# Start-up reordering: W1 loads paced and put first, tile 0's product begun during the first transposes, W2 loads moved to the Activation queue

A Trainium2 kernel in raw Bass, reviewed for correctness before it was run.

## The reference

~~~python
import numpy as np
import jax
import jax.numpy as jnp
def _softmax(x, axis=-1):
    return jax.nn.softmax(x, axis=axis)
def _gelu(x):
    return jax.nn.gelu(x, approximate=True)
def _silu(x):
    return jax.nn.silu(x)
def _sigmoid(x):
    return jax.nn.sigmoid(x)
def _layernorm(x, axis=-1, eps=1e-05):
    m = jnp.mean(x, axis=axis, keepdims=True)
    v = jnp.var(x, axis=axis, keepdims=True)
    return (x - m) / jnp.sqrt(v + eps)
def _scatter_add(tgt, idx, src, axis=0):
    return tgt.at[idx].add(src)
def _segment_sum(src, seg, n):
    return jax.ops.segment_sum(src, seg, n)
kernel_name = 'mk_rec_standalone_d1_rec_r8_0d7084'
def setup_inputs(seed: int=0):
    np.random.seed(seed)
    _w = jnp.asarray
    def _rec_inputs():
        import jax
        import jax.numpy as jnp
        _rk = jax.random.key(seed)
        r_conts = jax.random.uniform(jax.random.fold_in(_rk, 1), (2048, 13), jnp.float32, 0.0, 1)
        r_cates = jnp.stack([jax.random.randint(jax.random.fold_in(jax.random.fold_in(_rk, 2), 0), (2048,), 2, 12500, jnp.int32), jax.random.randint(jax.random.fold_in(jax.random.fold_in(_rk, 2), 1), (2048,), 1, 99999, jnp.int32), jax.random.randint(jax.random.fold_in(jax.random.fold_in(_rk, 2), 2), (2048,), 0, 12500, jnp.int32), jax.random.randint(jax.random.fold_in(jax.random.fold_in(_rk, 2), 3), (2048,), 5, 12500, jnp.int32), jax.random.randint(jax.random.fold_in(jax.random.fold_in(_rk, 2), 4), (2048,), 20, 99993, jnp.int32), jax.random.randint(jax.random.fold_in(jax.random.fold_in(_rk, 2), 5), (2048,), 0, 99993, jnp.int32), jax.random.randint(jax.random.fold_in(jax.random.fold_in(_rk, 2), 6), (2048,), 2, 99999, jnp.int32), jax.random.randint(jax.random.fold_in(jax.random.fold_in(_rk, 2), 7), (2048,), 2, 99995, jnp.int32), jax.random.randint(jax.random.fold_in(jax.random.fold_in(_rk, 2), 8), (2048,), 0, 99999, jnp.int32), jax.random.randint(jax.random.fold_in(jax.random.fold_in(_rk, 2), 9), (2048,), 2, 99986, jnp.int32), jax.random.randint(jax.random.fold_in(jax.random.fold_in(_rk, 2), 10), (2048,), 4, 99999, jnp.int32), jax.random.randint(jax.random.fold_in(jax.random.fold_in(_rk, 2), 11), (2048,), 15, 99999, jnp.int32), jax.random.randint(jax.random.fold_in(jax.random.fold_in(_rk, 2), 12), (2048,), 0, 99989, jnp.int32), jax.random.randint(jax.random.fold_in(jax.random.fold_in(_rk, 2), 13), (2048,), 5, 99990, jnp.int32), jax.random.randint(jax.random.fold_in(jax.random.fold_in(_rk, 2), 14), (2048,), 2, 99996, jnp.int32), jax.random.randint(jax.random.fold_in(jax.random.fold_in(_rk, 2), 15), (2048,), 3, 99994, jnp.int32), jax.random.randint(jax.random.fold_in(jax.random.fold_in(_rk, 2), 16), (2048,), 0, 99998, jnp.int32), jax.random.randint(jax.random.fold_in(jax.random.fold_in(_rk, 2), 17), (2048,), 13, 99998, jnp.int32), jax.random.randint(jax.random.fold_in(jax.random.fold_in(_rk, 2), 18), (2048,), 10, 12498, jnp.int32), jax.random.randint(jax.random.fold_in(jax.random.fold_in(_rk, 2), 19), (2048,), 0, 99999, jnp.int32), jax.random.randint(jax.random.fold_in(jax.random.fold_in(_rk, 2), 20), (2048,), 0, 99995, jnp.int32), jax.random.randint(jax.random.fold_in(jax.random.fold_in(_rk, 2), 21), (2048,), 1, 99998, jnp.int32), jax.random.randint(jax.random.fold_in(jax.random.fold_in(_rk, 2), 22), (2048,), 1, 99997, jnp.int32), jax.random.randint(jax.random.fold_in(jax.random.fold_in(_rk, 2), 23), (2048,), 2, 99989, jnp.int32), jax.random.randint(jax.random.fold_in(jax.random.fold_in(_rk, 2), 24), (2048,), 6, 12500, jnp.int32), jax.random.randint(jax.random.fold_in(jax.random.fold_in(_rk, 2), 25), (2048,), 2, 99995, jnp.int32)], axis=1)
        return (r_conts, r_cates)
    r_conts, r_cates = _rec_inputs()
    def _L0_rec_setup():
        import jax, jax.numpy as jnp
        import numpy as np
        CONT_FIELD = 13
        CATE_FIELD = 26
        VOCAB = 12500
        EMB_DIM = 64
        HIDDEN = [1024, 1024]
        B = 2048
        N_FIELDS = CONT_FIELD + CATE_FIELD
        COMB = N_FIELDS * (N_FIELDS - 1) // 2
        FIRST = EMB_DIM * N_FIELDS + COMB
        _ROWS, _COLS = np.triu_indices(N_FIELDS, k=1)
        ROWS = jnp.asarray(_ROWS)
        COLS = jnp.asarray(_COLS)
        def _layernorm(x, g, b, eps=1e-05):
            mu = jnp.mean(x, axis=-1, keepdims=True)
            var = jnp.mean((x - mu) ** 2, axis=-1, keepdims=True)
            return (x - mu) * jax.lax.rsqrt(var + eps) * g + b
        key = jax.random.key(seed)
        ks = jax.random.split(key, 12)
        a = np.square(3.0 / (CATE_FIELD * EMB_DIM))
        inp = {'conts': jax.random.uniform(ks[0], (B, CONT_FIELD), dtype=jnp.float32), 'cates': jax.random.randint(ks[1], (B, CATE_FIELD), 0, VOCAB), 'combs': jax.random.normal(ks[2], (B, COMB), dtype=jnp.float32), 'emb_table': jax.random.uniform(ks[3], (VOCAB, EMB_DIM), minval=-a, maxval=a, dtype=jnp.float32), 'W1': jax.random.normal(ks[4], (FIRST, HIDDEN[0]), dtype=jnp.float32) * (6.0 / (FIRST + HIDDEN[0])) ** 0.5, 'b1': jnp.zeros((HIDDEN[0],), jnp.float32), 'ln1_g': jnp.ones((HIDDEN[0],), jnp.float32), 'ln1_b': jnp.zeros((HIDDEN[0],), jnp.float32), 'W2': jax.random.normal(ks[5], (HIDDEN[0], HIDDEN[1]), dtype=jnp.float32) * (6.0 / (HIDDEN[0] + HIDDEN[1])) ** 0.5, 'b2': jnp.zeros((HIDDEN[1],), jnp.float32), 'ln2_g': jnp.ones((HIDDEN[1],), jnp.float32), 'ln2_b': jnp.zeros((HIDDEN[1],), jnp.float32), 'Wout': jax.random.normal(ks[6], (HIDDEN[1], 1), dtype=jnp.float32) * (6.0 / (HIDDEN[1] + 1)) ** 0.5, 'bout': jnp.zeros((1,), jnp.float32)}
        return inp
    _L0_rec_all = _L0_rec_setup()
    _L0_rec_in = {k: v for k, v in _L0_rec_all.items() if k in ('combs', 'emb_table', 'W1', 'b1', 'ln1_g', 'ln1_b', 'W2', 'b2', 'ln2_g', 'ln2_b', 'Wout', 'bout')}
    del _L0_rec_all
    return {'r_conts': r_conts, 'r_cates': r_cates, 'L0_rec_combs': _L0_rec_in['combs'], 'L0_rec_emb_table': _L0_rec_in['emb_table'], 'L0_rec_W1': _L0_rec_in['W1'], 'L0_rec_b1': _L0_rec_in['b1'], 'L0_rec_ln1_g': _L0_rec_in['ln1_g'], 'L0_rec_ln1_b': _L0_rec_in['ln1_b'], 'L0_rec_W2': _L0_rec_in['W2'], 'L0_rec_b2': _L0_rec_in['b2'], 'L0_rec_ln2_g': _L0_rec_in['ln2_g'], 'L0_rec_ln2_b': _L0_rec_in['ln2_b'], 'L0_rec_Wout': _L0_rec_in['Wout'], 'L0_rec_bout': _L0_rec_in['bout']}
def reference(r_conts, r_cates, L0_rec_combs, L0_rec_emb_table, L0_rec_W1, L0_rec_b1, L0_rec_ln1_g, L0_rec_ln1_b, L0_rec_W2, L0_rec_b2, L0_rec_ln2_g, L0_rec_ln2_b, L0_rec_Wout, L0_rec_bout):
    import jax
    import jax.numpy as jnp
    def _L0_rec_ref(conts, cates, combs, emb_table, W1, b1, ln1_g, ln1_b, W2, b2, ln2_g, ln2_b, Wout, bout):
        import jax, jax.numpy as jnp
        import numpy as np
        CONT_FIELD = 13
        CATE_FIELD = 26
        VOCAB = 12500
        EMB_DIM = 64
        HIDDEN = [1024, 1024]
        B = 2048
        N_FIELDS = CONT_FIELD + CATE_FIELD
        COMB = N_FIELDS * (N_FIELDS - 1) // 2
        FIRST = EMB_DIM * N_FIELDS + COMB
        _ROWS, _COLS = np.triu_indices(N_FIELDS, k=1)
        ROWS = jnp.asarray(_ROWS)
        COLS = jnp.asarray(_COLS)
        def _layernorm(x, g, b, eps=1e-05):
            mu = jnp.mean(x, axis=-1, keepdims=True)
            var = jnp.mean((x - mu) ** 2, axis=-1, keepdims=True)
            return (x - mu) * jax.lax.rsqrt(var + eps) * g + b
        cont_emb = emb_table[:CONT_FIELD][None, :, :] * conts[:, :, None]
        cate_emb = emb_table[cates]
        cc = jnp.concatenate([cont_emb, cate_emb], axis=1)
        gram = jnp.einsum('bfd,bgd->bfg', cc, cc)
        pairs = gram[:, ROWS, COLS]
        X = jnp.concatenate([cont_emb.reshape(cc.shape[0], -1), cate_emb.reshape(cc.shape[0], -1), pairs], axis=1)
        X = jax.nn.relu(_layernorm(X @ W1 + b1, ln1_g, ln1_b))
        X = jax.nn.relu(_layernorm(X @ W2 + b2, ln2_g, ln2_b))
        logit = jax.nn.sigmoid(X @ Wout + bout)
        return logit
    y = _L0_rec_ref(r_conts, r_cates, L0_rec_combs, L0_rec_emb_table, L0_rec_W1, L0_rec_b1, L0_rec_ln1_g, L0_rec_ln1_b, L0_rec_W2, L0_rec_b2, L0_rec_ln2_g, L0_rec_ln2_b, L0_rec_Wout, L0_rec_bout)
    return y
_drawn_inputs = setup_inputs
def setup_inputs(seed=0):
    import zlib
    import numpy as np
    out = dict(_drawn_inputs(seed))
    spreads = {'L0_rec_b1': (0.0, 0.1),
     'L0_rec_ln1_g': (1.0, 0.6),
     'L0_rec_ln1_b': (0.0, 2.0),
     'L0_rec_b2': (0.0, 0.589),
     'L0_rec_ln2_g': (1.0, 0.2),
     'L0_rec_ln2_b': (0.0, 0.35)}
    factors = {'r_conts': 64.0, 'L0_rec_emb_table': 64.0, 'L0_rec_W1': 64.0}
    for name, (base, spread) in spreads.items():
        noise = np.random.default_rng([zlib.crc32(name.encode()), seed]).standard_normal(out[name].shape)
        drawn = base * np.exp(spread * noise) if base else spread * noise
        out[name] = jnp.asarray(drawn.astype(out[name].dtype))
    for name, factor in factors.items():
        out[name] = (out[name] * factor).astype(out[name].dtype)
    return out
~~~

## The kernel before

This version passed the check below.

Parts that the change does not touch are left out, as marked.

~~~python
from contextlib import ExitStack
import numpy as np
import concourse.bass as bass
from concourse import mybir
F32 = mybir.dt.float32
F32R = mybir.dt.float32r
I32 = mybir.dt.int32
U32 = mybir.dt.uint32
ALU = mybir.AluOpType
ACT = mybir.ActivationFunctionType
P = 128
BATCH = 2048
TILES = BATCH // P
CONT = 13
CATE = 26
FIELDS = CONT + CATE
DIM = 64
VOCAB = 12500
HID = 1024
HALF = HID // 2
EPS = 1e-5
PAIR_ROW0 = FIELDS * DIM
EK = CATE * DIM // P
CC = CONT * CATE
NN = CONT * (CONT - 1) // 2
PACKED = CC + NN + CONT + 1
FT = 3
PART = PACKED - FT * P
V_AT = PART - 1 - CONT
DIAG = 25
DIAGS = 13
SHARED = PART + 3 * DIAG
WHOLE = 5 * DIAG
WIN = P + 2 * CONT + P - 2
FAC_AT = CC % P
FAC = FAC_AT + NN + CONT + 1
FK = 6
KT = EK + FK
K2 = HID // P
GROUPS = ((0, 4), (4, 7), (7, 10), (10, 13))
NG = len(GROUPS)
QUAD = 32
FILLS = 16
PER_FILL = 2
G_ROW = CATE * QUAD
G_WRAP = (CATE * CATE - 1) * QUAD
G_AGAIN = DIAGS - 1
G_PITCH = (CATE + DIAGS) * G_ROW
V_TILES = (CONT + 1) // 2
FIRST_K = ((0, 1, 2), (3, 4, 5, 6), (7, 8, 9), (10, 11, 12))
def field_of(f):
    return 2 * f if f < EK else 2 * (f - EK) + 1
def pair_row(i, j):
    i, j = min(i, j), max(i, j)
    return PAIR_ROW0 + i * FIELDS - i * (i + 1) // 2 + (j - i - 1)
def feature_rows():
    rows = np.zeros((P, FK), np.int32)
    packed = [pair_row(i, CONT + g) for g in range(CATE) for i in range(CONT)]
    packed += [pair_row(i, (i + k) % CONT) for k in range(1, CONT // 2 + 1) for i in range(CONT)]
    packed += [0] * (CONT + 1)
    for c, r in enumerate(packed):
        rows[c % P, c // P] = r
    for k in range(1, DIAGS + 1):
        for f in range(DIAG):
            a, b = (f, f + k) if f + k < CATE else (f + 1, f + k - CATE)
            slot, at = diag_place(k)
            rows[at + f, slot] = pair_row(CONT + field_of(a), CONT + field_of(b))
# ... lines 68 to 74 left out
def build(nc, conts, cates, emb, W1, b1, g1, be1, W2, b2, g2, be2, Wout, bout, rows, out):
    h1_dram = nc.dram_tensor("h1_scratch", (P, TILES, HID), F32, kind="Internal").ap()
    dots_dram = nc.dram_tensor("dots_scratch", (4, G_PITCH), F32, kind="Internal").ap()
    with ExitStack() as both:
        def sb(name, shape, dt=F32, ctx=both):
            return ctx.enter_context(nc.sbuf_tensor(name, shape, dt))
        def sem(name):
            return both.enter_context(nc.semaphore(name))
        raw = ExitStack()
        raw_hi = [sb(f"raw_hi{k}", [P, HID], F32, raw) for k in range(KT)]
        raw_lo = [sb(f"raw_lo{k}", [P, HID], F32, raw) for k in range(KT)]
        raw.close()
        w1_hi = sb("w1_hi", [P, KT, HID], F32R)
        w1_lo = sb("w1_lo", [P, KT, HID], F32R)
        x_both = sb("x_both", [P, 2, 32, P], F32R)
        x_hi, x_lo = x_both[:, 0, :, :], x_both[:, 1, :, :]
        xb = sb("xb", [P, CATE * DIM])
        dots = sb("dots", [4 * CATE, 4, CATE, QUAD])
        feats = sb("feats", [P, PACKED])
# ... lines 94 to 102 left out
        eT = sb("eT", [P, CONT])
        vbd = sb("vbd", [P, V_TILES, CONT])
        win_hi = sb("win_hi", [P, WIN], F32R)
        win_lo = sb("win_lo", [P, WIN], F32R)
# ... lines 107 to 132 left out
        def pb(name):
            return both.enter_context(nc.psum_tensor(name, [P, 2, HALF], F32))
# ... lines 135 to 175 left out
        acc_ready = sem("acc_ready")
        w1_free = sem("w1_free")
        ln = sem("ln")
        sqrt_done = sem("sqrt_done")
        norm_act = sem("norm_act")
        norm_dve = sem("norm_dve")
        h1_out = sem("h1_out")
        w2_in = [sem(f"w2_in{k}") for k in range(K2)]
        w2_hi_done = sem("w2_hi_done")
        w2_done = sem("w2_done")
        g1_in = sem("g1_in")
# ... lines 187 to 201 left out
        LN_STEPS = 8
        def at(x):
            return slice(x, x + 1) if isinstance(x, int) else bass.ds(x, 1)
        block = both.enter_context(nc.Block())
        def stands_alone(eng):
            eng.sem_inc(passed, 1)
        def rows_of(k):
            return P if k < EK + FT else SHARED if k == EK + FT else WHOLE
        def gram_part(q, part):
            bank = (gr, tr)[q // 2 % 2][0:4 * CATE, q % 2, 0:PER_FILL * 8 * CATE]
            return bank.rearrange("p (c h g t) -> p h t g c", c=PER_FILL, h=2, g=CATE)[:, part]
        def v_rows(n):
            m = min(P, CONT * DIM - n * P)
            return raw_hi[EK + n][0:m, :] if n < FK else h1_row[0:m, :]
        @block.sync
        def _(sp):
            sp.dma_start(e13[:, 0, :], emb[0:CONT, :]).then_inc(e13_in, 16)
            sp.dma_start(e13[:, 1, :], emb[0:CONT, :]).then_inc(e13_in, 16)
            for n in range(V_TILES):
                sp.dma_start(v_rows(n), W1[n * P:n * P + v_rows(n).shape[0], :]).then_inc(v_rows_in[n], 16)
            for k in range(EK):
                r = CONT * DIM + k * P
                sp.dma_start(raw_lo[k][:, :], W1[r:r + P, :]).then_inc(w1_in[k], 16)
            def dots_round_trip(x):
                sp.wait_ge(gram_taken, FILLS * x + FILLS)
                stands_alone(sp)
                sp.wait_ge(late_in, 32 * DIAGS * x)
                stands_alone(sp)
                for s in range(4):
                    src = dots[s::4, s, :, :]
                    sp.dma_start(dots_dram[s, 0:CATE * G_ROW].rearrange("(f n) -> f n", n=G_ROW),
                                 src.rearrange("p g j -> p (g j)")).then_inc(dots_out, 16)
                    again = dots_dram[s, G_WRAP:G_WRAP + G_AGAIN * G_ROW].rearrange("(f n) -> f n", n=G_ROW)
                    sp.dma_start(again[:, QUAD:], src[0:G_AGAIN, 1:, :].rearrange("p g j -> p (g j)")
                                 ).then_inc(dots_out, 16)
                sp.wait_ge(dots_out, 128 * x + 128)
                sp.wait_ge(late_done, x)
                step = G_ROW + QUAD
                for k in range(1, DIAGS + 1):
                    slot, row = diag_place(k)
                    for buf, base in ((late, k * QUAD), (late_t, k * G_ROW)):
# ... lines 243 to 245 left out
                        sp.dma_start(dst, src).then_inc(late_in, 16)
            sp.wait_ge(w1_in[EK + FT], 16)
            sp.dma_start(raw_lo[EK + FT][PART - 1:PART, :], b1.unsqueeze(0)).then_inc(b1_in, 16)
            dots_round_trip(0)
            dots_round_trip(1)
            for x in range(2, 4):
                dots_round_trip(x)
            with sp.Fori(0, (TILES - 4) // 2) as i:
                for u in range(2):
                    dots_round_trip(2 * i + (4 + u))
            def load_h1(x, par):
                if not isinstance(x, int) or x >= 2:
                    sp.wait_ge(t2_ready, x - 1)
                    stands_alone(sp)
                sp.dma_start(h1[par][:, :], h1_dram[:, at(x), :].rearrange("p o n -> p (o n)")).then_inc(h1_in[par], 16)
            for k in range(K2):
                sp.wait_ge(w1_free, k + 1)
                sp.dma_start(raw_lo[k][:, :], W2[k * P:k * P + P, :]).then_inc(w2_in[k], 16)
            sp.wait_ge(w1_free, 12)
            sp.wait_ge(h1_out, 16 * 2)
            load_h1(0, 0)
            load_h1(1, 1)
            sp.wait_ge(w1_free, 16)
            sp.dma_start(b2_bc, b2.unsqueeze(0).to_broadcast([P, HID])).then_inc(par_in, 16)
            sp.dma_start(g2_bc, g2.unsqueeze(0).to_broadcast([P, HID])).then_inc(par_in, 16)
            sp.dma_start(be2_bc, be2.unsqueeze(0).to_broadcast([P, HID])).then_inc(par_in, 16)
            sp.dma_start(wout_bc, Wout.rearrange("n o -> o n").to_broadcast([P, HID])).then_inc(par_in, 16)
            sp.wait_ge(h1_out, 16 * TILES)
            with sp.Fori(0, (TILES - 2) // 2) as i:
                for u in range(2):
                    load_h1(2 * i + (2 + u), u)
            sp.wait_ge(prob_done, 1)
            sp.dma_start(out.rearrange("(p x) o -> p (x o)", x=TILES), prob[:, :]).then_inc(out_done, 16)
            sp.wait_ge(out_done, 16)
        @block.gpsimd
        def _(pool):
# ... lines 282 to 289 left out
            def gather(x, par, first=False, last=False):
                if not isinstance(x, int) or x >= 2:
                    for g in range(NG):
                        n = 16 * 2 * (GROUPS[g][1] - GROUPS[g][0])
                        pool.wait_ge(gathered[g], (x - 1) * n)
                pool.wait_ge(cates_in[par], 8 * x + 16 - 8 * par)
# ... lines 296 to 309 left out
                stands_alone(pool)
                if not last:
                    load_cates(x + 2, par)
                for g, (a, b) in enumerate(GROUPS):
                    if not first:
                        pool.wait_ge(trans_ready, NG * (x - 1) + g + 1)
                        stands_alone(pool)
                    for f in range(2 * a, 2 * b):
                        nc.gpsimd.indirect_dma_start(
                            out=xb[:, f * DIM:(f + 1) * DIM], out_offset=None, in_=emb,
                            in_offset=bass.IndirectOffsetOnAxis(ap=idx[:, par, f:f + 1], axis=0),
                        ).then_inc(gathered[g], 16)
# ... lines 322 to 325 left out
            for s in range(FK):
                m = rows_of(EK + s)
                nc.gpsimd.indirect_dma_start(
                    out=raw_lo[EK + s][0:m, :], out_offset=None, in_=W1,
                    in_offset=bass.IndirectOffsetOnAxis(ap=rows_sb[0:m, s:s + 1], axis=0),
                ).then_inc(w1_in[EK + s], 16)
            gather(1, 1)
            with pool.Fori(0, (TILES - 4) // 2) as i:
# ... lines 334 to 351 left out
        def _(pe):
            def three(o, a, b, w, v, first, last):
                nc.tensor.matmul(o, a, w, start=first, stop=False)
                nc.tensor.matmul(o, a, v, start=False, stop=False)
                return nc.tensor.matmul(o, b, w, start=False, stop=last)
            def half_k_tile(par, kt, h):
                row = kt if kt < EK else 26 + kt - EK
                m = rows_of(kt)
                return three(acc[par][:, h, :], x_hi[0:m, row, :], x_lo[0:m, row, :],
                             w1_hi[0:m, kt, h * HALF:(h + 1) * HALF],
                             w1_lo[0:m, kt, h * HALF:(h + 1) * HALF], kt == 0, kt == KT - 1)
            def transpose_group(x, g, first=False):
                a, b = GROUPS[g]
                n = 16 * 2 * (b - a)
                pe.wait_ge(gathered[g], n * x + n)
                if g > 0:
                    pe.wait_ge(ts_lo, NG * x + g)
                elif not first:
                    pe.wait_ge(gram_taken, FILLS * x)
                for kt in range(a, b):
                    last = nc.tensor.transpose(tr[:, 0, (kt - a) * P:(kt - a + 1) * P],
                                               xb[:, kt * P:(kt + 1) * P], ident[:, :])
                last.then_inc(trans_ready, 1)
            def cont_cate(x, g):
                pe.wait_ge(ts_lo, NG * x + g + 1)
                for kt in range(*GROUPS[g]):
                    row = 2 * CONT * kt
                    for t in range(row // P, (row + 2 * CONT - 1) // P + 1):
                        o = P - (row - t * P)
                        starts = row <= t * P
                        ends = t < FT - 1 and row + 2 * CONT >= (t + 1) * P
                        three(tr[:, 1, t * P:(t + 1) * P], win_hi[:, o:o + P], win_lo[:, o:o + P],
                              x_hi[:, kt, :], x_lo[:, kt, :], starts, ends)
            def factor(x):
                for t, n in ((FT - 1, P), (FT, PART)):
                    o = (t - FT + 1) * P
                    for part in (fac_hi, fac_lo):
                        nc.tensor.matmul(tr[0:n, 1, t * P:(t + 1) * P], part[:, o:o + n], one_r[:, :],
                                         start=t == FT and part is fac_hi, stop=part is fac_lo)
                pe.wait_ge(factors, x + 1)
                for t in range(FT):
                    nc.tensor.transpose(tr[:, 0, t * P:(t + 1) * P], feats[:, t * P:(t + 1) * P], ident[:, :])
                nc.tensor.transpose(tr[0:PART, 0, FT * P:(FT + 1) * P], feats[:, FT * P:PACKED],
                                    ident[:, :]).then_inc(f_trans, 1)
            x_dots = x_both[0:DIM, :, 0:CATE, :].rearrange("p h f (s j) -> p h (f s) j", s=4)
            def gram(x, q, first=False):
                if q >= 4 or not first:
                    pe.wait_ge(gram_taken, FILLS * x + q - 3)
                if q == 2:
                    pe.wait_ge(feat_done, x + 1)
                n = 4 * CATE
                for c in range(PER_FILL):
                    j = PER_FILL * q + c
                    last = nc.tensor.matmul((gr, tr)[q // 2 % 2][0:n, q % 2, c * 2 * n:(c + 1) * 2 * n], x_dots[:, 0, :, j],
                                            x_dots[:, :, :, j], start=True, stop=True)
                last.then_inc(gram_ready, 1)
            pe.wait_ge(ident_ready, 2)
            pe.wait_ge(e13_in, 32)
            nc.tensor.transpose(tr[:, 0, 0:CONT], e13[:, :, :].rearrange("p a d -> p (a d)"),
                                ident[0:CONT, 0:CONT]).then_inc(eT_ready, 1)
            pe.wait_ge(vbd_ready, 1)
            nc.tensor.matmul(tr[:, 1, 0:NN], ones, ee, start=True, stop=True).then_inc(s_ready, 1)
            for n in range(V_TILES):
                pe.wait_ge(v_rows_in[n], 16)
                rows_n = v_rows(n)
                for h in range(2):
                    last = nc.tensor.matmul(acc[1][0:CONT, h, :], vbd[0:rows_n.shape[0], n, :],
                                            rows_n[:, h * HALF:(h + 1) * HALF],
                                            start=n == 0, stop=n == V_TILES - 1)
            last.then_inc(v_done, 1)
            pe.wait_ge(setup_done, 1)
            for g in range(NG):
                transpose_group(0, g, first=True)
                cont_cate(0, g)
            factor(0)
            for q in range(FILLS):
                gram(0, q, first=True)
            def iteration(x, par, first=False, last=False):
                if not isinstance(x, int) or x >= 2:
                    pe.wait_ge(norm_act, x - 1)
                    pe.wait_ge(norm_dve, x - 1)
                for kt in range(KT):
                    if first:
                        pe.wait_ge(w1_split, kt + 1)
                    if kt == EK:
                        pe.wait_ge(f_lo, x + 1)
                    if kt == EK + FT:
                        pe.wait_ge(late_done, x + 1)
                    for h in range(2):
                        done = half_k_tile(par, kt, h)
                        if kt >= EK + 2 and not last:
                            if kt == EK + 2 and h == 1:
                                done.then_inc(f_used, 1)
                            for q in range(2):
                                gram(x + 1, 4 * (kt - EK - 2) + 2 * h + q)
                    if kt == KT - 1:
                        done.then_inc(acc_ready, 1)
                    elif last:
                        done.then_inc(w1_free, 1)
                    if last:
                        if kt == EK + FT:
                            transpose2(0, 0)
                        continue
                    for g, (a, b) in enumerate(GROUPS):
                        if kt == b - 1:
                            if g > 0:
                                cont_cate(x + 1, g - 1)
                            transpose_group(x + 1, g)
                    if kt == EK:
                        cont_cate(x + 1, NG - 1)
                        factor(x + 1)
            def transpose2(x, par):
                t = tr if par == 0 else gr
                if isinstance(x, int) and x < 2:
                    pe.wait_ge(feat_done, TILES)
                    pe.wait_ge(gram_taken, FILLS * TILES)
                pe.wait_ge(h1_in[par], 8 * x + 16 - 8 * par)
                if not isinstance(x, int) or x >= 2:
                    pe.wait_ge(y_ready, K2 * (x - 1))
                for k in range(K2):
                    last = nc.tensor.transpose(t[:, k // 4, (k % 4) * P:(k % 4 + 1) * P],
                                               h1[par][:, k * P:(k + 1) * P], ident[:, :])
                last.then_inc(t2_ready, 1)
            iteration(0, 0, first=True)
            iteration(1, 1)
            iteration(2, 0)
            with pe.Fori(0, (TILES - 4) // 2) as i:
                for u in range(2):
                    iteration(2 * i + (3 + u), 1 - u)
            iteration(TILES - 1, 1, last=True)
            def product2(x, par, first=False, last=False):
                if not isinstance(x, int) or x >= 2:
                    pe.wait_ge(h2_done, x - 1)
                else:
                    pe.wait_ge(norm_act, TILES - 1 + x)
                    pe.wait_ge(norm_dve, TILES - 1 + x)
                pe.wait_ge(y_split, x + 1)
                for k in range(K2):
                    if first:
                        pe.wait_ge(w2_done, k + 1)
                    for h in range(2):
                        done = three(acc[par][:, h, :], y_hi[:, par, k, :], y_lo[:, par, k, :],
                                     w2_hi[:, k, h * HALF:(h + 1) * HALF],
                                     w2_lo[:, k, h * HALF:(h + 1) * HALF], k == 0, k == K2 - 1)
                    if k == 1 and not last:
                        transpose2(x + 1, 1 - par)
                done.then_inc(acc2_ready, 1)
            product2(0, 0, first=True)
            product2(1, 1)
            with pe.Fori(0, (TILES - 4) // 2) as i:
                for u in range(2):
                    product2(2 * i + (2 + u), u)
            product2(TILES - 2, 0)
            product2(TILES - 1, 1, last=True)
        @block.scalar
        def _(act):
            conts_v = conts.rearrange("(p x) f -> p x f", x=TILES)
            def load_conts(x, par, first=False):
                if not first:
                    act.wait_ge(factors, x - 1)
                    stands_alone(act)
# ... lines 513 to 515 left out
            def h1_store(x):
# ... lines 517 to 519 left out
                act.dma_start(h1_dram[:, at(x), :].rearrange("p o n -> p (o n)"), h1_row[:, :]).then_inc(h1_out, 16)
            load_conts(0, 0, first=True)
            load_conts(1, 1, first=True)
            act.dma_start(rows_sb[:, :], rows.bitcast(U32)).then_inc(rows_in, 16)
            with nc.allow_non_contiguous_dma(reason="a parameter to each partition"):
                act.dma_start(g1_col[:, :], g1.rearrange("(n p) -> p n", p=P)).then_inc(g1_in, 16)
                act.dma_start(be1_col[:, :], be1.rearrange("(n p) -> p n", p=P)).then_inc(g1_in, 16)
            act.dma_start(bout_bc[:, :], bout.unsqueeze(0).to_broadcast([P, 1])).then_inc(g1_in, 16)
            def split_group(x, g):
                a, b = GROUPS[g]
                n = (b - a) * P
                act.wait_ge(trans_ready, NG * x + g + 1)
                nc.scalar.copy(x_hi[:, a:b, :].rearrange("p k b -> p (k b)"), tr[:, 0, 0:n]).then_inc(ts_hi, 1)
                act.wait_ge(ts_hi, 2 * NG * x + 2 * g + 1)
                nc.scalar.copy(x_hi[0:DIM, EK + a:EK + b, :], x_hi[DIM:P, a:b, :]).then_inc(ts_hi, 1)
            def factors_copy(x):
                act.wait_ge(f_trans, x + 1)
                nc.scalar.copy(feats[:, 0:FT * P], tr[:, 0, 0:FT * P])
                if not isinstance(x, int) or x >= 1:
                    act.wait_ge(late_done, x)
                nc.scalar.copy(late[0:PART, 0, :], tr[0:PART, 0, FT * P:]).then_inc(factors_t, 1)
            def take_dots(x, q, first=False):
                act.wait_ge(gram_ready, FILLS * x + q + 1)
                if q == 0 and not first:
                    act.wait_ge(dots_out, 128 * x)
                nc.scalar.mul(dots[:, :, :, PER_FILL * q:PER_FILL * (q + 1)], gram_part(q, 0), 0.5).then_inc(gram_half, 1)
            def features(x, first=False):
                act.wait_ge(feat_done, x + 1)
                if not first:
                    act.wait_ge(f_used, x)
                nc.scalar.copy(x_hi[:, 26:26 + FT, :].rearrange("p k b -> p (k b)"),
                               feats[:, 0:FT * P]).then_inc(f_hi, 1)
            def norm1(x, par):
                act.wait_ge(ln, LN_STEPS * x + 3)
                nc.scalar.activation(st[:, 1:2], st[:, 0:1], ACT.Sqrt).then_inc(sqrt_done, 1)
                act.wait_ge(ln, LN_STEPS * x + 8)
                if not isinstance(x, int) or x >= 1:
                    act.wait_ge(h1_out, 16 * x)
                nc.scalar.activation(h1_row[:, 0:HALF], acc[par][:, 0, :], ACT.Identity,
                                     bias=st[:, 7:8], scale=st[:, 6:7]).then_inc(norm_act, 1)
            def w1_hi_part(k):
                act.wait_ge(w1_in[k], 16)
                if k == EK:
                    act.wait_ge(v_done, 1)
                if k == EK + FT:
                    act.wait_ge(b1_in, 16)
                    nc.scalar.copy(raw_lo[k][V_AT:V_AT + CONT, :],
                                   acc[1][0:CONT, :, :].rearrange("p h n -> p (h n)")).then_inc(v_in, 1)
                    act.wait_ge(v_in, 1)
                m = rows_of(k)
                nc.scalar.copy(w1_hi[0:m, k, :], raw_lo[k][0:m, :]).then_inc(w1_rounded, 1)
            split_group(0, 0)
            for g, ks in enumerate(FIRST_K):
                for k in ks:
                    w1_hi_part(k)
                if g < NG - 1:
                    split_group(0, g + 1)
            factors_copy(0)
            for q in range(FILLS):
                take_dots(0, q, first=True)
            features(0, first=True)
            def iteration(x, par, first=False, last=False):
                if not first:
                    norm1(x - 1, 1 - par)
                else:
                    for k in range(EK, KT):
                        w1_hi_part(k)
                for g in range(NG):
                    split_group(x + 1, g)
                    if g == 0 and not first:
                        h1_store(x - 1)
                    if g == 1 and not last:
                        load_conts(x + 2, par)
                factors_copy(x + 1)
                for q in range(FILLS):
                    take_dots(x + 1, q)
                features(x + 1)
            iteration(0, 0, first=True)
            iteration(1, 1)
            iteration(2, 0)
            with act.Fori(0, (TILES - 6) // 2) as i:
                for u in range(2):
                    iteration(2 * i + (3 + u), 1 - u)
            iteration(TILES - 3, 1)
            iteration(TILES - 2, 0, last=True)
            norm1(TILES - 2, 0)
            h1_store(TILES - 2)
            def relu1(x, par):
                t = tr if par == 0 else gr
                act.wait_ge(t2_ready, x + 1)
                if not isinstance(x, int) or x >= 1:
                    act.wait_ge(y_split, x)
                for k in range(K2):
                    nc.scalar.activation(y[:, k, :], t[:, k // 4, (k % 4) * P:(k % 4 + 1) * P], ACT.Relu,
                                         bias=be1_col[:, k:k + 1], scale=g1_col[:, k:k + 1]).then_inc(y_ready, 1)
            def norm2(x, par):
                act.wait_ge(ln, LN_STEPS * x + (LN_STEPS * TILES + 3))
                nc.scalar.activation(st[:, 1:2], st[:, 0:1], ACT.Sqrt).then_inc(sqrt_done, 1)
                act.wait_ge(ln, LN_STEPS * x + (LN_STEPS * TILES + 8))
                if not isinstance(x, int) or x >= 2:
                    act.wait_ge(a2_mul, x - 1)
                nc.scalar.activation(n2[par][:, :], h2, ACT.Identity,
                                     bias=st[:, 7:8], scale=st[:, 6:7]).then_inc(n2_ready, 1)
            for k in range(K2):
                act.wait_ge(w2_in[k], 16)
                nc.scalar.copy(w2_hi[:, k, :], raw_lo[k][:, :]).then_inc(w2_hi_done, 1)
            act.wait_ge(g1_in, 48)
            act.wait_ge(w1_free, 11)
            relu1(0, 0)
            norm1(TILES - 1, 1)
            h1_store(TILES - 1)
            act.wait_ge(acc_ready, TILES)
            relu1(1, 1)
            norm2(0, 0)
            relu1(2, 0)
            norm2(1, 1)
            relu1(3, 1)
            norm2(2, 0)
            relu1(4, 0)
            with act.Fori(0, (TILES - 6) // 2) as i:
                for u in range(2):
# ... lines 641 to 649 left out
        def _(dve):
            TT = nc.vector.tensor_tensor
            TS = nc.vector.tensor_scalar
            STT = nc.vector.scalar_tensor_tensor
# ... lines 654 to 667 left out
            hop = CONT + 2
            nc.vector.tensor_copy(vflat[0:DIM, 0::hop], eT[0:DIM, 0::2])
            nc.vector.tensor_copy(vflat[DIM:P, 1::hop], eT[DIM:P, 1::2])
            for k in range(1, CONT // 2 + 1):
                o = (k - 1) * CONT
                TT(ee[:, o:o + CONT - k], eT[0:DIM, 0:CONT - k], eT[0:DIM, k:CONT], ALU.mult)
                last = TT(ee[:, o + CONT - k:o + CONT], eT[0:DIM, CONT - k:CONT], eT[0:DIM, 0:k], ALU.mult)
            last.then_inc(vbd_ready, 1)
            nc.vector.tensor_copy(win[0:DIM, P:P + CONT], eT[0:DIM, :])
            step(nc.vector.tensor_copy(win[DIM:P, P + CONT:P + 2 * CONT], eT[DIM:P, :]))
            dve.wait_ge(setup, done[0])
            step(nc.vector.tensor_copy(win_hi[:, :], win))
# ... lines 680 to 688 left out
            dve.wait_ge(setup, done[0])
            TT(fac_lo[:, :], fac, fac_hi[:, :].bitcast(F32), ALU.subtract).then_inc(setup_done, 1)
            def split_group(x, g):
                a, b = GROUPS[g]
                n = (b - a) * P
                dve.wait_ge(ts_hi, 2 * NG * x + 2 * g + 1)
                TT(x_lo[:, a:b, :].rearrange("p k b -> p (k b)"), tr[:, 0, 0:n],
                   x_hi[:, a:b, :].rearrange("p k b -> p (k b)").bitcast(F32), ALU.subtract)
                dve.wait_ge(ts_hi, 2 * NG * x + 2 * g + 2)
                TT(x_lo[0:DIM, EK + a:EK + b, :].rearrange("p k b -> p (k b)"), tr[DIM:P, 0, 0:n],
                   x_hi[DIM:P, a:b, :].rearrange("p k b -> p (k b)").bitcast(F32),
                   ALU.subtract).then_inc(ts_lo, 1)
            def w1_lo_part(k):
                m = rows_of(k)
                dve.wait_ge(w1_rounded, k + 1)
                TT(w1_lo[0:m, k, :], raw_lo[k][0:m, :], w1_hi[0:m, k, :].bitcast(F32), ALU.subtract).then_inc(w1_split, 1)
            def packed_factors(x, par):
                dve.wait_ge(conts_in[par], 16 * x + 32 - 16 * par)
# ... lines 707 to 719 left out
            def take_dots(x, q):
                dve.wait_ge(gram_half, FILLS * x + q + 1)
                to = dots[:, :, :, PER_FILL * q:PER_FILL * (q + 1)]
                TT(to, gram_part(q, 1), to, ALU.add).then_inc(gram_taken, 1)
            def features_lo(x):
                dve.wait_ge(f_hi, x + 1)
                TT(x_lo[:, 26:26 + FT, :].rearrange("p k b -> p (k b)"), feats[:, 0:FT * P],
                   x_hi[:, 26:26 + FT, :].rearrange("p k b -> p (k b)").bitcast(F32),
                   ALU.subtract).then_inc(f_lo, 1)
            def late_features(x):
                dve.wait_ge(late_in, 32 * DIAGS * x + 32 * DIAGS)
                dve.wait_ge(feat_done, x + 1)
# ... lines 732 to 745 left out
            def layer_norm(x, rows, used):
# ... lines 747 to 761 left out
                dve.wait_ge(ln, b + 6)
                if used is not None:
                    dve.wait_ge(*used)
                TT(st[:, 6:7], st[:, 2:3], st[:, 4:5], ALU.mult).then_inc(ln, 1)
                dve.wait_ge(ln, b + 7)
                STT(st[:, 7:8], mv[:, 0:1], -1.0, st[:, 6:7], ALU.mult, ALU.mult).then_inc(ln, 1)
            def norm1(x, par):
                dve.wait_ge(acc_ready, x + 1)
                first = isinstance(x, int) and x == 0
                layer_norm(x, acc[par], None if first else (norm_act, x))
                if not first:
                    dve.wait_ge(h1_out, 16 * x)
                TS(h1_row[:, HALF:HID], acc[par][:, 1, :], mv[:, 0:1], st[:, 6:7],
                   ALU.subtract, ALU.mult).then_inc(norm_dve, 1)
            packed_factors(0, 0)
            split_group(0, 0)
            for g, ks in enumerate(FIRST_K):
                for k in ks:
                    w1_lo_part(k)
                if g < NG - 1:
                    split_group(0, g + 1)
            packed_features(0)
            for q in range(FILLS):
                take_dots(0, q)
            features_lo(0)
            def iteration(x, par, first=False):
                if not first:
                    norm1(x - 1, 1 - par)
                else:
                    for k in range(EK, KT):
                        w1_lo_part(k)
                packed_factors(x + 1, 1 - par)
                for g in range(NG):
                    split_group(x + 1, g)
                late_features(x)
                packed_features(x + 1)
                for q in range(FILLS):
                    take_dots(x + 1, q)
                features_lo(x + 1)
            iteration(0, 0, first=True)
            iteration(1, 1)
            iteration(2, 0)
            with dve.Fori(0, (TILES - 4) // 2) as i:
                for u in range(2):
                    iteration(2 * i + (3 + u), 1 - u)
            norm1(TILES - 2, 0)
            for k in range(K2):
                dve.wait_ge(w2_hi_done, k + 1)
                TT(w2_lo[:, k, :], raw_lo[k][:, :], w2_hi[:, k, :].bitcast(F32), ALU.subtract).then_inc(w2_done, 1)
            late_features(TILES - 1)
            def split_y(x, par):
                dve.wait_ge(y_ready, K2 * x + K2)
                if not isinstance(x, int) or x >= 2:
                    dve.wait_ge(acc2_ready, x - 1)
                nc.vector.tensor_copy(y_hi[:, par, :, :], y[:, :, :]).then_inc(y_hi_done, 1)
                dve.wait_ge(y_hi_done, x + 1)
                TT(y_lo[:, par, :, :], y[:, :, :], y_hi[:, par, :, :].bitcast(F32), ALU.subtract).then_inc(y_split, 1)
            def norm2(x, par):
                dve.wait_ge(acc2_ready, x + 1)
                if not isinstance(x, int) or x >= 1:
                    dve.wait_ge(n2_ready, x)
                TT(h2.rearrange("p (h n) -> p h n", h=2), acc[par][:, :, :],
                   b2_bc.rearrange("p (h n) -> p h n", h=2), ALU.add).then_inc(h2_done, 1)
                dve.wait_ge(h2_done, x + 1)
                layer_norm(x + TILES, h2.rearrange("p (h n) -> p h n", h=2), None)
            def product_out(x, par):
                dve.wait_ge(a2_ready, x + 1)
                if not isinstance(x, int) or x >= 1:
                    dve.wait_ge(logit_done, x)
                STT(r2, a2[par][:, :], 0.0, wout_bc, ALU.max, ALU.mult,
# ... lines 832 to 858 left out
_INS = ["r_conts", "r_cates", "L0_rec_emb_table", "L0_rec_W1", "L0_rec_b1", "L0_rec_ln1_g", "L0_rec_ln1_b",
        "L0_rec_W2", "L0_rec_b2", "L0_rec_ln2_g", "L0_rec_ln2_b", "L0_rec_Wout", "L0_rec_bout"]
def kernel(**inputs):
# ... lines 862 to 865 left out
    for name in _INS:
        a = np.ascontiguousarray(inputs[name])
        arrays[f"in_{name}"] = a
        args.append(nc.dram_tensor(f"in_{name}", a.shape, mybir.dt.from_np(a.dtype), kind="ExternalInput").ap())
    arrays["feature_rows"] = feature_rows()
    args.append(nc.dram_tensor("feature_rows", (P, FK), I32, kind="ExternalInput").ap())
    args.append(nc.dram_tensor("out", (BATCH, 1), F32, kind="ExternalOutput").ap())
# ... lines 873 to 876 left out
~~~

## The change

The change shortens the two ends of the first layer. W1's categorical row blocks are now loaded before the rows for the continuous fields, at most three transfers in flight. PE starts tile 0's product group by group as soon as each group's transposes and weight splits are ready. At the far end the Activation engine issues the W2 loads itself as W1 blocks become free, two blocks ahead of its rounding copies. VectorE runs the last late features between W2 splits.

~~~diff
--- before.py
+++ after.py
@@ -46,8 +46,9 @@
 G_WRAP = (CATE * CATE - 1) * QUAD
 G_AGAIN = DIAGS - 1
 G_PITCH = (CATE + DIAGS) * G_ROW
 V_TILES = (CONT + 1) // 2
+IN_FLIGHT = 3
 FIRST_K = ((0, 1, 2), (3, 4, 5, 6), (7, 8, 9), (10, 11, 12))
 def field_of(f):
     return 2 * f if f < EK else 2 * (f - EK) + 1
 def pair_row(i, j):
@@ -216,13 +217,20 @@
         @block.sync
         def _(sp):
             sp.dma_start(e13[:, 0, :], emb[0:CONT, :]).then_inc(e13_in, 16)
             sp.dma_start(e13[:, 1, :], emb[0:CONT, :]).then_inc(e13_in, 16)
-            for n in range(V_TILES):
-                sp.dma_start(v_rows(n), W1[n * P:n * P + v_rows(n).shape[0], :]).then_inc(v_rows_in[n], 16)
-            for k in range(EK):
-                r = CONT * DIM + k * P
-                sp.dma_start(raw_lo[k][:, :], W1[r:r + P, :]).then_inc(w1_in[k], 16)
+            landed = []
+            for k in range(EK + V_TILES):
+                if k >= IN_FLIGHT:
+                    sp.wait_ge(landed[k - IN_FLIGHT], 16)
+                if k < EK:
+                    r = CONT * DIM + k * P
+                    landed.append(w1_in[k])
+                    sp.dma_start(raw_lo[k][:, :], W1[r:r + P, :]).then_inc(w1_in[k], 16)
+                else:
+                    n = k - EK
+                    landed.append(v_rows_in[n])
+                    sp.dma_start(v_rows(n), W1[n * P:n * P + v_rows(n).shape[0], :]).then_inc(v_rows_in[n], 16)
             def dots_round_trip(x):
                 sp.wait_ge(gram_taken, FILLS * x + FILLS)
                 stands_alone(sp)
                 sp.wait_ge(late_in, 32 * DIAGS * x)
@@ -257,11 +265,8 @@
                 if not isinstance(x, int) or x >= 2:
                     sp.wait_ge(t2_ready, x - 1)
                     stands_alone(sp)
                 sp.dma_start(h1[par][:, :], h1_dram[:, at(x), :].rearrange("p o n -> p (o n)")).then_inc(h1_in[par], 16)
-            for k in range(K2):
-                sp.wait_ge(w1_free, k + 1)
-                sp.dma_start(raw_lo[k][:, :], W2[k * P:k * P + P, :]).then_inc(w2_in[k], 16)
             sp.wait_ge(w1_free, 12)
             sp.wait_ge(h1_out, 16 * 2)
             load_h1(0, 0)
             load_h1(1, 1)
@@ -410,28 +415,39 @@
             nc.tensor.transpose(tr[:, 0, 0:CONT], e13[:, :, :].rearrange("p a d -> p (a d)"),
                                 ident[0:CONT, 0:CONT]).then_inc(eT_ready, 1)
             pe.wait_ge(vbd_ready, 1)
             nc.tensor.matmul(tr[:, 1, 0:NN], ones, ee, start=True, stop=True).then_inc(s_ready, 1)
+            pe.wait_ge(setup_done, 1)
+            for g in range(NG):
+                transpose_group(0, g, first=True)
+                cont_cate(0, g)
+                for kt in range(*GROUPS[g]):
+                    pe.wait_ge(w1_split, kt + 1)
+                    for h in range(2):
+                        half_k_tile(0, kt, h)
+            factor(0)
+            for q in range(FILLS):
+                gram(0, q, first=True)
             for n in range(V_TILES):
                 pe.wait_ge(v_rows_in[n], 16)
                 rows_n = v_rows(n)
                 for h in range(2):
                     last = nc.tensor.matmul(acc[1][0:CONT, h, :], vbd[0:rows_n.shape[0], n, :],
                                             rows_n[:, h * HALF:(h + 1) * HALF],
                                             start=n == 0, stop=n == V_TILES - 1)
             last.then_inc(v_done, 1)
-            pe.wait_ge(setup_done, 1)
-            for g in range(NG):
-                transpose_group(0, g, first=True)
-                cont_cate(0, g)
-            factor(0)
-            for q in range(FILLS):
-                gram(0, q, first=True)
             def iteration(x, par, first=False, last=False):
                 if not isinstance(x, int) or x >= 2:
                     pe.wait_ge(norm_act, x - 1)
                     pe.wait_ge(norm_dve, x - 1)
-                for kt in range(KT):
+                if first:
+                    for g in range(NG):
+                        if g > 0:
+                            cont_cate(x + 1, g - 1)
+                        transpose_group(x + 1, g)
+                    cont_cate(x + 1, NG - 1)
+                    factor(x + 1)
+                for kt in range(EK if first else 0, KT):
                     if first:
                         pe.wait_ge(w1_split, kt + 1)
                     if kt == EK:
                         pe.wait_ge(f_lo, x + 1)
@@ -456,9 +472,9 @@
                         if kt == b - 1:
                             if g > 0:
                                 cont_cate(x + 1, g - 1)
                             transpose_group(x + 1, g)
-                    if kt == EK:
+                    if kt == EK and not first:
                         cont_cate(x + 1, NG - 1)
                         factor(x + 1)
             def transpose2(x, par):
                 t = tr if par == 0 else gr
@@ -567,26 +583,24 @@
                                    acc[1][0:CONT, :, :].rearrange("p h n -> p (h n)")).then_inc(v_in, 1)
                     act.wait_ge(v_in, 1)
                 m = rows_of(k)
                 nc.scalar.copy(w1_hi[0:m, k, :], raw_lo[k][0:m, :]).then_inc(w1_rounded, 1)
-            split_group(0, 0)
             for g, ks in enumerate(FIRST_K):
                 for k in ks:
                     w1_hi_part(k)
-                if g < NG - 1:
-                    split_group(0, g + 1)
+                split_group(0, g)
             factors_copy(0)
             for q in range(FILLS):
                 take_dots(0, q, first=True)
             features(0, first=True)
             def iteration(x, par, first=False, last=False):
                 if not first:
                     norm1(x - 1, 1 - par)
-                else:
-                    for k in range(EK, KT):
-                        w1_hi_part(k)
                 for g in range(NG):
                     split_group(x + 1, g)
+                    if g == 1 and first:
+                        for k in range(EK, KT):
+                            w1_hi_part(k)
                     if g == 0 and not first:
                         h1_store(x - 1)
                     if g == 1 and not last:
                         load_conts(x + 2, par)
@@ -619,11 +633,15 @@
                 if not isinstance(x, int) or x >= 2:
                     act.wait_ge(a2_mul, x - 1)
                 nc.scalar.activation(n2[par][:, :], h2, ACT.Identity,
                                      bias=st[:, 7:8], scale=st[:, 6:7]).then_inc(n2_ready, 1)
-            for k in range(K2):
-                act.wait_ge(w2_in[k], 16)
-                nc.scalar.copy(w2_hi[:, k, :], raw_lo[k][:, :]).then_inc(w2_hi_done, 1)
+            for k in range(K2 + 2):
+                if k < K2:
+                    act.wait_ge(w1_free, k + 1)
+                    act.dma_start(raw_lo[k][:, :], W2[k * P:k * P + P, :]).then_inc(w2_in[k], 16)
+                if k >= 2:
+                    act.wait_ge(w2_in[k - 2], 16)
+                    nc.scalar.copy(w2_hi[:, k - 2, :], raw_lo[k - 2][:, :]).then_inc(w2_hi_done, 1)
             act.wait_ge(g1_in, 48)
             act.wait_ge(w1_free, 11)
             relu1(0, 0)
             norm1(TILES - 1, 1)
@@ -773,27 +791,25 @@
                     dve.wait_ge(h1_out, 16 * x)
                 TS(h1_row[:, HALF:HID], acc[par][:, 1, :], mv[:, 0:1], st[:, 6:7],
                    ALU.subtract, ALU.mult).then_inc(norm_dve, 1)
             packed_factors(0, 0)
-            split_group(0, 0)
             for g, ks in enumerate(FIRST_K):
                 for k in ks:
                     w1_lo_part(k)
-                if g < NG - 1:
-                    split_group(0, g + 1)
+                split_group(0, g)
             packed_features(0)
             for q in range(FILLS):
                 take_dots(0, q)
             features_lo(0)
             def iteration(x, par, first=False):
                 if not first:
                     norm1(x - 1, 1 - par)
-                else:
-                    for k in range(EK, KT):
-                        w1_lo_part(k)
                 packed_factors(x + 1, 1 - par)
                 for g in range(NG):
                     split_group(x + 1, g)
+                    if g == 1 and first:
+                        for k in range(EK, KT):
+                            w1_lo_part(k)
                 late_features(x)
                 packed_features(x + 1)
                 for q in range(FILLS):
                     take_dots(x + 1, q)
@@ -807,9 +823,10 @@
             norm1(TILES - 2, 0)
             for k in range(K2):
                 dve.wait_ge(w2_hi_done, k + 1)
                 TT(w2_lo[:, k, :], raw_lo[k][:, :], w2_hi[:, k, :].bitcast(F32), ALU.subtract).then_inc(w2_done, 1)
-            late_features(TILES - 1)
+                if k == K2 - 3:
+                    late_features(TILES - 1)
             def split_y(x, par):
                 dve.wait_ge(y_ready, K2 * x + K2)
                 if not isinstance(x, int) or x >= 2:
                     dve.wait_ge(acc2_ready, x - 1)
~~~

## The check

The check is the build for the chip, then a run in the instruction-level simulator with its race detector on. The run must end, and the outputs must be finite and agree with the reference within bounds. The ways it can end:

A. it passes
B. a data race: two accesses to the same memory (SBUF, PSUM or DRAM) that nothing orders, a PSUM bank conflict among them
C. a semaphore race: a wait that different increments can meet, or an increment or clear that is not ordered with a wait and can change what the wait sees
D. deadlock or hang: instructions wait on each other for ever, whether the build finds the cycle, the simulator stops, or the run times out
E. NaN or inf turns up in an output or on the way
F. wrong values: finite, but they differ from the reference by more than the check allows
G. a read of memory that was never written or still holds another tile's data, or an access out of bounds
H. the build refuses the kernel: no space, an operand or instruction that the hardware rules do not allow, or a check of the builder such as low-precision accumulation
I. the chip stops the program with an error

## The review, before the run

**Paced loads (SP).** `sp.wait_ge(landed[k - IN_FLIGHT], 16)` waits on `w1_in[k]` or `v_rows_in[n]`. Each of these gets exactly one DMA of 16, so only one increment can meet the wait. None of these DMAs depends on another engine, so the paced loads do not keep SP from the `b1` load and `dots_round_trip(0)`.

**Tile 0's early product (PE).**
- For group g, `cont_cate(0, g)` has already waited `ts_lo >= g+1`, so `x_hi` and `x_lo` are ready.
- The weights wait on `w1_split >= kt+1`. Group 0 needs kt=3, which sits in `FIRST_K[1]`. Scalar and Vector reach it right after `split_group(0, 0)`, which needs only `trans_ready` 1. Groups 1 to 3 need at most 7, 10 and 13, all split before their own `split_group`. No cycle.
- `acc[0]` starts at kt=0 and continues with `start=False` at kt=13. In between, PE writes `tr`, `gr` and `acc[1]`, which are separate PSUM tensors. No `start` there clears `acc[0]`'s bits.

**Overwriting x.** `split_group(1, g)` waits on `trans_ready` from `transpose_group(1, g)`. PE now issues that after all of tile 0's kt 0..12 and all of `gram(0, q)`. `transpose_group(1, 0)` still waits `gram_taken >= 16`. Rows 26 to 31 stay guarded by `f_used`, `f_lo` and `late_done`, and by the `acc_ready` wait in Vector's `norm1`.

**Continuous-field product.**
- `v_rows(n)` shares storage with `w1_hi[:, EK+n, :]`. Scalar's `w1_hi_part(EK)` waits `v_done`, and the later blocks follow in order.
- `v_rows(6)` is `h1_row`, which `norm1(0)` writes only after `acc_ready`.
- `acc[1]` is read by Scalar for block 16. PE reuses it in `iteration(1)`, after waiting `w1_split` up to 19.

**First iteration.**
- Scalar and Vector both place blocks 13..18 after `split_group(1, 1)`. PE needs no `w1_split` for transposes, `cont_cate` or `factor(1)`, so groups 2 and 3 proceed.
- Block 16 waits `b1_in`, which SP issues before any dots wait.
- At kt=15, `gram(1, 2)` waits `feat_done >= 2`. Vector reaches it through `late_features(0)`, which depends on SP's round trip and `gram_taken` 16, both satisfied. This is the same chain as before.
- The skipped `GROUPS` triggers (kt 3, 6, 9, 12) and `kt == EK and not first` avoid issuing the groups twice.

**W2.**
- Scalar waits `w1_free >= k+1` before the DMA into `raw_lo[k]`, then `w2_in[k-2]` before each copy. That covers PE's last reads of W1 block k.
- Vector runs `late_features(TILES - 1)` after six splits. `w2_hi_done` 6 needs Scalar at k=7, hence `w1_free` 8. PE gives 16 before its `late_done >= 16` wait at kt=16. No cycle.
- SP's `load_h1` keeps its waits `w1_free >= 12` and `h1_out >= 32`. It did not need the W2 loads for ordering.

**Least trusted place.** Scalar now runs `w1_hi_part(0..2)` before `split_group(0, 0)`. Formerly that split's `trans_ready` wait put every write of `w1_hi` after `setup_done`. Now blocks 0 to 2 wait on `w1_in` alone. The set-up scratch `win`, `fac`, `ones` and `ee` is passed as bare views, and the lines that place them are left out. If they lay in `raw_hi[0..2]`, Scalar's copies would race with Vector's set-up and PE's `ones`/`ee` matmul. Blocks from 3 on are still behind `split_group(0, 0)`. Scratch in `feats`, `late`, `x_both` or `raw_hi` rows 3 to 12 would be safe. Nothing shown puts scratch in the first three rows.

**Numerics and build.** The summation order per tile is unchanged, and so are shapes and dtypes. All added waits are static.

Chances: A 0.77, B 0.11, C 0.02, D 0.04, E 0.01, F 0.02, G 0.01, H 0.01, I 0.01.

Forecast: A

## The result

The version passed the check.

## Which parts matter

Each of these was run through the same check:

- the change without its part at lines 50 to 224 (from `FIRST_K = ((0, 1, 2), (3, 4, 5, 6), (7, 8, 9), (10, 11, 12))`) of the kernel before: passed the check
- the change without its part at lines 623 to 782 (from `for k in range(K2):`) of the kernel before: deadlocked ("DeadlockException: Deadlock detected! / simulate(): machine quiescent with 41 timeline(s) still parked — deadlock: /   core 0 I-1205: parked on DeviceAcquire { device: Engine { engine: PE, component: WAIT_STAGE }, role: OTHER, parts: DeviceParts { mask: 65535, mode: 0 } }")

## Why

The full change passes. Most of the risky places rest on waits that can be counted; one, named at the end of this section, the text does not settle.

**Engine order at the start.** PE now starts tile 0's product between transpose groups.
- For group 0, PE waits `pe.wait_ge(w1_split, kt + 1)` up to kt = 3, so it needs 4. Only after that does it issue `transpose_group(0, 1)`.
- `FIRST_K[0]` holds only blocks 0, 1 and 2. Vector must therefore reach `w1_lo_part(3)` without needing group 1's transposes.
- The new order on both engines is blocks 0..2, `split_group(0, 0)`, blocks 3..6, `split_group(0, 1)`. Four splits are done before anything needs `trans_ready` 2. Groups 1, 2 and 3 need 7, 10 and 13, which `FIRST_K` supplies in the same way.

**The run with a part left out.** Lines 623 to 782 cover Scalar's W2 loop and Vector's start-up order. Putting the old text back there deadlocked. Each engine in code order:
- PE: the wait for `w1_split >= 4`, and after it `transpose_group(0, 1)`.
- Vector, old order: `split_group(0, 0)`, blocks 0, 1, 2, `split_group(0, 1)`, and only then block 3.
- Scalar, new order: blocks 0..2, `split_group(0, 0)`, blocks 3..6, `split_group(0, 1)`.

PE waits for Vector's fourth split. Vector stands at `split_group(0, 1)`, waiting for `ts_hi` 3. Scalar would give that in its own `split_group(0, 1)`, but it waits for `trans_ready` 2, which PE has yet to give. The cycle closes.

A second fault in that run lies later in the code. The old Scalar loop waits on `w2_in[k]`, while the SP loop that issued the W2 loads stays deleted, so nothing raises those semaphores. PE stops in group 0, so by code order the first cycle comes first. The message names only a PE wait stage and `I-1205`. It does not tell the two apart, and neither fault was run alone.

**The paced loads.** Leaving out lines 50 to 224 passed, so neither the new load order nor `IN_FLIGHT` is needed for correctness. They add no hang either: each wait is for a DMA that SP itself issued three loads earlier and that no other engine holds back, and each `landed` semaphore belongs to one DMA of 16.

**Tile 0's accumulation.** `acc[0]` starts at kt = 0 and goes on from kt = 13 with `start=False`. The matmuls in between write `tr`, `gr` and `acc[1]`, so no start falls in its banks. Running the continuous-field product in `acc[0]` would overwrite the open sum in partitions 0 to 12 (not run).

**Rows of the continuous fields.** The first six tiles lie in `raw_hi[EK + n]`, the storage of `w1_hi`. Scalar overwrites them from `w1_hi_part(EK)` on, after `act.wait_ge(v_done, 1)`. The seventh lies in `h1_row`, which `norm1(0)` writes after `acc_ready`.

**W2.** Scalar loads over block k only after `act.wait_ge(w1_free, k + 1)`. Vector runs `late_features(TILES - 1)` after six splits. These need `w1_free` 8, and PE gives 16 before its wait at kt = 16. Had PE's `late_done` wait come before the eighth `w1_free`, these waits would have closed a cycle (not run).

**Not settled by the text.** The lines that place `win`, `fac`, `ones` and `ee` are left out. Scalar may now write `w1_hi` blocks 0..2 before set-up ends. The run with the race detector on reported nothing there, but the text alone does not show why.

## On a chip

The PSUM skill page says that a start which clears another group's written bits gives wrong numbers and no error. `acc[0]` now stays open across the first transposes, the `gram` fills and the continuous-field product, and on a chip its safety rests on the separate PSUM tensors in the code. Whether pacing the loads or moving W2 to Scalar saves time there is shown by nothing above.

## The review in hindsight

The forecast was right. The deciding step was the count "Group 0 needs kt=3, which sits in `FIRST_K[1]`. Scalar and Vector reach it right after `split_group(0, 0)`". The run with the part left out deadlocked, and that same count closes the cycle once Vector keeps its old order.

The W2 step was also counted correctly: six splits need `w1_free` 8, and 16 are given before the `late_done` wait.

One thing is missing. The review never said that Vector's start-up order and PE's early product have to change together, or that the deleted SP loop and Scalar's new loads form a pair. Both could be read from the code. Its "least trusted place" was scratch whose placement is not printed, which the text indeed leaves open; the passing run found no race there.

## What to carry to other kernels

When one engine's work is moved earlier, count for each semaphore how many increments it now needs before its own next signal. Then check that every producer reaches that count without needing that signal. Here a group boundary of 4 against a batch of 3 blocks was enough to close a cycle when one engine kept its old order. When a DMA moves to another queue, check that the old issue, the new issue and the waits on its semaphore change together.
